# A change to a kernel

A Trainium2 kernel in raw Bass for eight cores. Each change is traced through the code before it is run; then its result is given, and at the end why.

## The inputs

From the reference program:

~~~python
kernel_name = 'mk_recurrent_d1_jaxref_2048_2f44d8'
def setup_inputs(seed: int = 0):
    np.random.seed(seed)
    _w = jnp.asarray
    def _L0_attn_setup():
        import jax, jax.numpy as jnp
        import numpy as np
        B, L, D, H = (2, 2048, 2048, 16)
        DH = D // H
        EPS = 1e-05
        def _delta_rule(q, k, v, beta):
            def step(S, inp):
                qt, kt, vt, bt = inp
                v_pred = jnp.einsum('bhk,bhkv->bhv', kt, S)
                delta = (vt - v_pred) * bt[..., None]
                S = S + kt[..., None] * delta[:, :, None, :]
                ot = jnp.einsum('bhk,bhkv->bhv', qt, S)
                return (S, ot)
            xs = (q.transpose(2, 0, 1, 3), k.transpose(2, 0, 1, 3), v.transpose(2, 0, 1, 3), beta.transpose(2, 0, 1))
            S0 = jnp.zeros(q.shape[:2] + (q.shape[-1], v.shape[-1]), q.dtype)
            _, o = jax.lax.scan(step, S0, xs)
            return o.transpose(1, 2, 0, 3)
        key = jax.random.key(seed)
        ks = jax.random.split(key, 6)
        s = 0.02
        return {'hidden_states': jax.random.normal(ks[0], (B, L, D), jnp.float32), 'Wq': jax.random.normal(ks[1], (D, D), jnp.float32) * s, 'Wk': jax.random.normal(ks[2], (D, D), jnp.float32) * s, 'Wv': jax.random.normal(ks[3], (D, D), jnp.float32) * s, 'Wb': jax.random.normal(ks[4], (D, H), jnp.float32) * s, 'o_norm_weight': jnp.ones((DH,), jnp.float32), 'Wo': jax.random.normal(ks[5], (D, D), jnp.float32) * s}
    _L0_attn_in = _L0_attn_setup()
    def _L0_ffn_setup():
        import jax, jax.numpy as jnp
        import numpy as np
        H = 2048
        E = 16
        K = 4
        I = 1408
        IS = 1408 * 2
        B, S = (1, 1024)
        key = jax.random.key(seed)
        ks = jax.random.split(key, 9)
        scale = 0.02
        return {'hidden_states': jax.random.normal(ks[0], (B, S, H), dtype=jnp.float32), 'gate_w': jax.random.normal(ks[1], (E, H), dtype=jnp.float32) * scale, 'w_gate': jax.random.normal(ks[2], (E, H, I), dtype=jnp.float32) * scale, 'w_up': jax.random.normal(ks[3], (E, H, I), dtype=jnp.float32) * scale, 'w_down': jax.random.normal(ks[4], (E, I, H), dtype=jnp.float32) * scale, 'sw_gate': jax.random.normal(ks[5], (H, IS), dtype=jnp.float32) * scale, 'sw_up': jax.random.normal(ks[6], (H, IS), dtype=jnp.float32) * scale, 'sw_down': jax.random.normal(ks[7], (IS, H), dtype=jnp.float32) * scale}
    _L0_ffn_in = _L0_ffn_setup()
    _d = {
        "L0_attn_hidden_states": _L0_attn_in["hidden_states"],
        "L0_attn_Wq": _L0_attn_in["Wq"],
        "L0_attn_Wk": _L0_attn_in["Wk"],
        "L0_attn_Wv": _L0_attn_in["Wv"],
        "L0_attn_Wb": _L0_attn_in["Wb"],
        "L0_attn_o_norm_weight": _L0_attn_in["o_norm_weight"],
        "L0_attn_Wo": _L0_attn_in["Wo"],
        "L0_ffn_gate_w": _L0_ffn_in["gate_w"],
        "L0_ffn_w_gate": _L0_ffn_in["w_gate"],
        "L0_ffn_w_up": _L0_ffn_in["w_up"],
        "L0_ffn_w_down": _L0_ffn_in["w_down"],
        "L0_ffn_sw_gate": _L0_ffn_in["sw_gate"],
        "L0_ffn_sw_up": _L0_ffn_in["sw_up"],
        "L0_ffn_sw_down": _L0_ffn_in["sw_down"],
    }
    _x0 = _d["L0_attn_hidden_states"]
    _d["L0_attn_hidden_states"] = jax.random.normal(jax.random.fold_in(jax.random.key(seed), 1), (4, 2048, 2048), dtype=_x0.dtype)
    del _x0
    return _d
~~~

## The kernel

This version passes the check below. Parts that the changes do not touch are left out, as marked.

~~~python
import numpy as np
import ml_dtypes
import concourse.bass as bass
import concourse.bacc as bacc
import concourse.mybir as mybir
from concourse.bass_utils import run_bass_kernel_spmd
from contextlib import ExitStack
F32 = mybir.dt.float32
BF16 = mybir.dt.bfloat16
U8 = mybir.dt.uint8
I32 = mybir.dt.int32
U32 = mybir.dt.uint32
# ... lines 13 to 15 left out
D = 2048
KC = 16
# ... lines 18 to 20 left out
NCH = 8
HG = 8
NE = 16
FI = 1408
NI = 11
FS = 2816
KB = 1024
NSH = 22
NT = 16
NIT = 2 * NT
# ... lines 31 to 33 left out
def build():
    nc = bacc.Bacc("TRN2", target_bir_lowering=False)
    dr = lambda name, shape, dt=F32, kind="ExternalInput": nc.dram_tensor(name, shape, dt, kind=kind).ap()
    x_own = dr("x_own", [TOK, D])
    x_pre = dr("x_pre", [TOK, D])
    wq = dr("wq", [H, 128, KC, 128])
    wkv_d = dr("wkv", [2, 4, 128, KC, 512])
    wbg_d = dr("wbg", [128, KC, 32])
    gam_d = dr("gam", [DH, 1])
    wo_d = dr("wo", [4, 128, H, 512])
    w_gate = dr("w_gate", [NE, NI, 128, KC, 128])
    w_up = dr("w_up", [NE, NI, 128, KC, 128])
    w_down = dr("w_down", [NE, HB, 128, NI, 512])
    sw_gate = dr("sw_gate", [NSH, 128, KC, 128])
    sw_up = dr("sw_up", [NSH, 128, KC, 128])
    sw_down = dr("sw_down", [HB, 2, 128, NI, 512])
    cst = dr("cst", [128, 5 * 128], BF16)
    fconst = dr("fconst", [128, 24], F32)
# ... lines 52 to 58 stand in the diff
    out_d = dr("out", [TOK, D], F32, kind="ExternalOutput")
    ctx = ExitStack()
    EN = ctx.enter_context
# ... lines 62 to 68 stand in the diff
        def cv(off_kb, dt, shape):
            n = int(np.prod(shape)) * (2 if dt == BF16 else 4)
            off = int(off_kb * KB)
            ap = ar[:, off:off + n].bitcast(dt)
            if len(shape) == 2:
                return ap.rearrange("p (a b) -> p a b", a=shape[0])
            if len(shape) == 3:
                return ap.rearrange("p (a b c) -> p a b c", a=shape[0], b=shape[1])
            if len(shape) == 4:
                return ap.rearrange("p (a b c d) -> p a b c d", a=shape[0], b=shape[1], c=shape[2])
            return ap
        wkv = [cv(16 * i, BF16, (KC, 512)) for i in range(5)]
# ... lines 81 to 89 left out
        MTG = [cv(156 + 4 * i, BF16, (HG, 2, 128)) for i in range(2)]
# ... lines 91 to 94 left out
        S = cv(172, F32, (HG, 128))
        Sbf = [cv(176 + 2 * i, BF16, (HG, 128)) for i in range(2)]
        oraw = cv(180, BF16, (HG, 128))
        ob = cv(182, BF16, (HG, 128))
        oTs = [cv(184 + 2 * i, BF16, (HG * 128,)) for i in range(2)]
# ... lines 100 to 106 stand in the diff
        xbuf = [cv(104 + 8 * i, F32, (D,)) for i in range(3)]
        xnrow = [cv(128 + 4 * i, BF16, (D,)) for i in range(2)]
        junk = cv(136, BF16, (D,))
        xnst = [cv(140 + 4 * i, BF16, (KC, 128)) for i in range(2)]
        fill = cv(148, I32, (512,))
        ebeta = cv(150, F32, (NT, NE))
        bscr = [cv(151 + i, F32, (NT * NE,)) for i in range(3)]
# ... lines 114 to 127 left out
        selc = cv(34.75, BF16, (NCH, NE))
        cum = cv(35, BF16, (NCH + 1, NE))
        oneh = cv(36, F32, (32, NE))
        prod = cv(38, F32, (32, NE))
        cntf = cv(40, F32, (NE,))
        tabs = cv(199, I32, (NE, NCH, 4))
        cnts = cv(201, I32, (NE, 12))
        tabrow = cv(201.75, I32, (32, 4))
        rowidx = cv(202.25, I32, (32,))
        a_sb = cv(0, BF16, (NI, TOK))
# ... lines 138 to 152 stand in the diff
        kss, kx, ky, kt_s, krs = (col(n, HG) for n in ("kss", "kx", "ky", "kt_s", "krs"))
        oss, ox, oy, ot_s, ors = (col(n, HG) for n in ("oss", "ox", "oy", "ot_s", "ors"))
        qe = [col("qe0", HG), col("qe1", HG)]
        PS = EN(nc.psum_tensor("PS", [128, 4096], F32)).ap()
        bank = [PS[:, b * 512:(b + 1) * 512] for b in range(8)]
# ... lines 158 to 167 left out
        consts_in = sem("consts_in")
        x_in = [sem("x_in%d" % i) for i in range(3)]
        ln_stat, ln_sq, ln_var, ln_y0, ln_xn, ln_tr, ln_evd, ln_eva = (sem(n) for n in (
            "ln_stat", "ln_sq", "ln_var", "ln_y0", "ln_xn", "ln_tr", "ln_evd", "ln_eva"))
        bg_mm, bg_ev, be_exp, be_dve, be_out = (sem(n) for n in ("bg_mm", "bg_ev", "be_exp", "be_dve", "be_out"))
        xt_st = [sem("xt_st0"), sem("xt_st1")]
        xn_st = [sem("xn_st0"), sem("xn_st1")]
        w_in = [sem("w_in%d" % i) for i in range(5)]
        wq_in = [sem("wq_in%d" % i) for i in range(3)]
        xt_in = [sem("xt_in%d" % i) for i in range(3)]
        qx_in = sem("qx_in")
        x_mm = [sem("x_mm0"), sem("x_mm1")]
        x_ev = [sem("x_ev0"), sem("x_ev1")]
        a_mm, sq_mm, mt_mm, g_mm, ks_mm, tr_mm, ku_mm = (sem(n) for n in ("a_mm", "sq_mm", "mt_mm", "g_mm", "ks_mm", "tr_mm", "ku_mm"))
        mask_ev, g1_ev, mev, mtev, gev, r_ev, u_ev, s_ev, sbf_ev = (sem(n) for n in (
            "mask_ev", "g1_ev", "mev", "mtev", "gev", "r_ev", "u_ev", "s_ev", "sbf_ev"))
        k_sq, k_x, k_sh, k_y0, k_nw, k_rs, kb_ev, v_sc = (sem(n) for n in (
            "k_sq", "k_x", "k_sh", "k_y0", "k_nw", "k_rs", "kb_ev", "v_sc"))
# ... lines 186 to 192 stand in the diff
        rt_dve, rt_d4, rt_exp, rt_cum, rt_pos, rt_rows, rt_cnt = (sem(n) for n in (
            "rt_dve", "rt_d4", "rt_exp", "rt_cum", "rt_pos", "rt_rows", "rt_cnt"))
        fill_set, fill_st, tab_sc, tab_in = sem("fill_set"), sem("fill_st"), sem("tab_sc"), sem("tab_in")
        g_in = [sem("g_in%d" % i) for i in range(5)]
        u_in = [sem("u_in%d" % i) for i in range(5)]
        dn_in = [sem("dn_in%d" % i) for i in range(3)]
        xnT_in = sem("xnT_in")
        xg_in = [sem("xg_in%d" % i) for i in range(NCH)]
        xt_mm, xt_act, xt_dve = sem("xt_mm"), sem("xt_act"), sem("xt_dve")
        gu_mm, silu_out, a_out, dn_mm, y_act, y_dve = (sem(n) for n in (
# ... lines 203 to 214 stand in the diff
        NOWN = lambda it: NCH * (it // NT) + it % NT - NCH
        NQ = lambda kind, it: NT * (it // NT) + 2 * (it % NT) + (1 if kind == "qb" else 0)
        def own(it):
            return 0 <= it < NIT and it % NT >= NCH
        def pre(it):
            return 0 <= it < NIT and it % NT < NCH
        def bank_uses():
            uses = []
            for it in range(-1, NIT + 1):
                n, c = it + 1, it - 1
                if n < NIT:
                    uses.append(("kl", n))
                if own(c):
                    uses.append(("ol", c))
                if n < NIT:
                    uses.append(("kh", n))
                if pre(it):
                    uses.append(("qa", it))
                if own(it):
                    uses.append(("pl", it))
                if own(c):
                    uses.append(("oh", c))
                if n < NIT:
                    uses.append(("vl", n))
                if pre(it):
                    uses.append(("qb", it))
                if own(it):
                    uses += [("ph", it), ("nq", it)]
                if n < NIT:
                    uses.append(("vh", n))
                if own(c):
                    uses.append(("ot", c))
                if n < NIT:
                    uses.append(("kt", n))
# ... lines 249 to 251 left out
        xbank = lambda kind, it: bank[use[kind, it] % 2]
# ... lines 253 to 256 left out
        def bank_read(e, kind, it):
            u = use[kind, it]
            e.wait_ge(x_ev[u % 2], u // 2 + 1)
# ... lines 260 to 371 left out
        def pe_nq(t, it):
            bank_free(t, "nq", it)
            t.wait_ge(qsq_ev, NOWN(it) + 1)
# ... lines 375 to 377 left out
        def pe_o(t, kind, c):
# ... lines 379 to 383 left out
            for h in range(4):
                dst = xbank(kind, c)[:, h * 128:(h + 1) * 128]
# ... lines 386 to 388 left out
        def pe_ot(t, c):
            bank_free(t, "ot", c)
            t.wait_ge(ob_ev, NOWN(c) + 1)
            for h in range(HG):
                ins = t.transpose(xbank("ot", c).bitcast(BF16)[:, h * 128:(h + 1) * 128], ob[:, h, :], ident)
            ins.then_inc(x_mm[use["ot", c] % 2], 1)
        def pe_iteration(t, it):
# ... lines 396 to 409 left out
            if own(c):
# ... lines 411 to 417 left out
            if pre(it):
                pe_q(t, "qa", it, 0)
            if own(it):
# ... lines 421 to 423 left out
            if own(c):
                pe_o(t, "oh", c)
            if pre(it):
                pe_q(t, "qa", it, 1)
# ... lines 428 to 433 left out
            if pre(it):
                pe_q(t, "qb", it, 0)
            if own(it):
# ... lines 437 to 439 left out
            if pre(it):
                pe_q(t, "qb", it, 1)
            if own(it):
                pe_nq(t, it)
            if nxt:
                pe_proj(t, "vh", n, 0)
# ... lines 446 to 449 left out
            if nxt:
                pe_proj(t, "vh", n, 1)
            if cur:
                pe_step(t, it, 6)
            if own(c):
# ... lines 455 to 457 left out
        def pe_wo(t):
            for b in range(2):
                t.wait_ge(x_ev[b], (N_USE + 1 - b) // 2)
            t.wait_ge(mev, 6 * NIT)
            t.wait_ge(u_ev, NIT)
            for nb in range(4):
# ... lines 464 to 475 stand in the diff
                        pe_route(t)
        def pe_route(t):
            t.wait_ge(rt_cum, 1)
            for tt in range(NCH):
                t.matmul(bank[7][:, tt * 16:(tt + 1) * 16], maskP, selc[:, tt, :], start=True, stop=False)
                t.matmul(bank[7][:, tt * 16:(tt + 1) * 16], ones, cum[:, tt, :], start=False, stop=True)
            t.matmul(bank[7][:, 128:144], ones, cum[:, NCH, :], start=True, stop=True).then_inc(rt_pos, 1)
        def pe_xt(t, e):
            f = (e - 1) % 2
            for q in range(NCH):
# ... lines 486 to 491 left out
                elif e:
                    t.wait_ge(a_out, NI * e - (1 if q < 2 else 0))
                for c in range(KC):
                    ins = t.transpose(pairB[(2 + q + 2 * f) % 4][:, c * 128:(c + 1) * 128],
                                      xg[q][:, c * 128:(c + 1) * 128], ident)
                ins.then_inc(xt_mm, 1)
        def pe_gu(t, e, i, n0, n1):
            f = e % 2
            n = NI * e + i
            sl, st = n % 5, (i + f) % 2
            t.wait_ge(g_in[sl], 16 * (n // 5 + 1))
            t.wait_ge(u_in[sl], 16 * (n // 5 + 1))
# ... lines 504 to 508 left out
            for w, kg in ((wgsl[sl], 0), (wusl[sl], 2)):
# ... lines 510 to 519 left out
            ins.then_inc(gu_mm, 1)
        def pe_down(t, e, wj):
            f = e % 2
            t.wait_ge(a_out, NI * (e + 1))
            for hb in range(HB):
                d = HB * e + hb
                t.wait_ge(dn_in[d % 3], 16 * (d // 3 + 1))
                for j in range(NCH):
                    if hb:
                        if j % 2 == 0:
                            t.wait_ge(y_act, 16 * e + 4 * (hb - 1) + j // 2 + 1)
                        else:
                            t.wait_ge(y_dve, 16 * e + 4 * (hb - 1) + j // 2 + 1)
                    elif e + 1 < NE:
                        if j in (0, 4):
                            t.wait_ge(xt_act, 4 * (e + 1) + 3 + j // 4)
                        if j in (2, 6):
                            t.wait_ge(xt_dve, 4 * (e + 1) + 3 + j // 4)
                    for ic in range(NI):
                        ins = t.matmul(bank[(4 + j + 4 * f) % 8].shape_from_register(wj[j]),
                                       a_sb[:, ic, j * 128:(j + 1) * 128],
# ... lines 541 to 562 stand in the diff
            t.wait_ge(xnT_in, 16)
            for i in range(NSH):
                pe_gu(t, NE, i, None, None)
            t.wait_ge(a_out, NI * NE + NSH)
            for hb in range(HB):
                for half in range(2):
                    d = HB * NE + 2 * hb + half
                    t.wait_ge(dn_in[d % 3], 16 * (d // 3 + 1))
                    for tt in range(NCH):
                        if hb and half == 0:
                            t.wait_ge(f_tot, NCH * (hb - 1) + tt + 1)
                        for ic in range(NI):
                            ins = t.matmul(bank[tt], a_sh[half][:, ic, tt * 128:(tt + 1) * 128], wdsl[d % 3][:, ic, :],
                                           start=(half == 0 and ic == 0), stop=(half == 1 and ic == NI - 1))
# ... lines 577 to 580 left out
        def pe_program(t):
# ... lines 582 to 588 left out
            for it in range(-1, NIT + 1):
# ... lines 590 to 592 left out
        def dv_ln_stat(v, r):
# ... lines 594 to 597 left out
            v.tensor_reduce(mean_c[:, m:m + 1], xbuf[x], AX.X, ALU.add).then_inc(ln_stat, 1)
            v.wait_ge(ln_stat, 8 * r + 1)
            v.tensor_scalar_mul(mean_c[:, m:m + 1], mean_c[:, m:m + 1], 1.0 / D).then_inc(ln_stat, 1)
            v.wait_ge(ln_stat, 8 * r + 2)
            v.scalar_tensor_tensor(var_c[:, m:m + 1], mean_c[:, m:m + 1], -1.0, mean_c[:, m:m + 1],
                                   ALU.mult, ALU.mult).then_inc(ln_stat, 1)
            v.wait_ge(ln_stat, 8 * r + 3)
            v.wait_ge(ln_sq, r + 1)
            v.scalar_tensor_tensor(var_c[:, m:m + 1], ssum_c[:, m:m + 1], 1.0 / D, var_c[:, m:m + 1],
                                   ALU.mult, ALU.add).then_inc(ln_stat, 1)
            v.wait_ge(ln_stat, 8 * r + 4)
            v.tensor_scalar(var_c[:, m:m + 1], var_c[:, m:m + 1], 1e-5, None, ALU.add).then_inc(ln_var, 1)
            v.wait_ge(ln_y0, r + 1)
            v.wait_ge(ln_var, r + 1)
            v.scalar_tensor_tensor(tmp_c[:, m:m + 1], var_c[:, m:m + 1], -0.5, rstd_c[:, m:m + 1],
                                   ALU.mult, ALU.mult).then_inc(ln_stat, 1)
            v.wait_ge(ln_stat, 8 * r + 5)
            v.tensor_tensor(tmp_c[:, m:m + 1], tmp_c[:, m:m + 1], rstd_c[:, m:m + 1], ALU.mult).then_inc(ln_stat, 1)
            v.wait_ge(ln_stat, 8 * r + 6)
            v.scalar_tensor_tensor(rstd_c[:, m:m + 1], tmp_c[:, m:m + 1], 1.5, rstd_c[:, m:m + 1],
                                   ALU.add, ALU.mult).then_inc(ln_stat, 1)
            v.wait_ge(ln_stat, 8 * r + 7)
            v.scalar_tensor_tensor(nmb_c[:, m:m + 1], mean_c[:, m:m + 1], -1.0, rstd_c[:, m:m + 1],
                                   ALU.mult, ALU.mult).then_inc(ln_stat, 1)
# ... lines 622 to 627 left out
        def dv_bg(v, r):
            v.wait_ge(bg_mm, r + 1)
            v.tensor_copy(blg[:, r, :], bank[4 + r % 2][:, 0:32]).then_inc(bg_ev, 1)
        def dv_beta(v):
            xx, yy, tt = bscr[0], bscr[1], bscr[2]
            v.wait_ge(be_exp, 1)
            v.tensor_scalar(xx, ebeta, 1.0, 1e30, ALU.add, ALU.min).then_inc(be_dve, 1)
# ... lines 635 to 637 left out
            v.tensor_scalar(yy.bitcast(I32), yy.bitcast(I32), -1, MAGIC, ALU.mult, ALU.add).then_inc(be_dve, 1)
            for k in range(3):
                v.wait_ge(be_dve, 3 * k + 3)
                v.scalar_tensor_tensor(tt, xx, -0.5, yy, ALU.mult, ALU.mult).then_inc(be_dve, 1)
                v.wait_ge(be_dve, 3 * k + 4)
                v.tensor_tensor(tt, tt, yy, ALU.mult).then_inc(be_dve, 1)
# ... lines 644 to 646 left out
        def dv_masks(v, it):
            v.wait_ge(a_mm, it + 1)
            v.tensor_tensor(Mb[0], Mps, bc(maskLn), ALU.mult).then_inc(mask_ev, 1)
            v.tensor_tensor(MTG[0][:, :, 0, :], Mps, bc(maskUn), ALU.mult).then_inc(mask_ev, 1)
            v.wait_ge(mask_ev, 2 * it + 2)
            v.tensor_tensor(MTG[1][:, :, 1, :], MTG[0][:, :, 0, :], bc(ident), ALU.add).then_inc(g1_ev, 1)
        def dv_state(v, c):
# ... lines 654 to 656 left out
            else:
                v.tensor_tensor(S, S, Gps, ALU.add).then_inc(s_ev, 1)
        def dv_g(v, it, j):
# ... lines 660 to 664 left out
            dst = Gf if j == 6 else MTG[(j + 1) % 2][:, :, 1, :]
            v.tensor_tensor(dst, Gps, MTG[j % 2][:, :, 1, :], ALU.add).then_inc(gev, 1)
        def dv_k_y0(v, n):
# ... lines 668 to 670 left out
            v.tensor_scalar(kx, kss, 1e-24, None, ALU.add).then_inc(k_x, 1)
# ... lines 672 to 674 left out
            v.tensor_scalar(ky.bitcast(I32), ky.bitcast(I32), -1, MAGIC, ALU.mult, ALU.add).then_inc(k_y0, 1)
        def dv_o_y0(v, c):
            no = NOWN(c)
            v.wait_ge(o_sq, 2 * no + 2)
            bank_read(v, "nq", c)
            if no:
                v.wait_ge(o_rs, no)
            v.scalar_tensor_tensor(ox, oss, 1.0 / DH, qe[c % 2], ALU.mult, ALU.add).then_inc(o_x, 1)
            v.wait_ge(o_x, no + 1)
            v.tensor_scalar(oy.bitcast(I32), ox.bitcast(I32), 1, None, ALU.logical_shift_right).then_inc(o_sh, 1)
            v.wait_ge(o_sh, no + 1)
            v.tensor_scalar(oy.bitcast(I32), oy.bitcast(I32), -1, MAGIC, ALU.mult, ALU.add).then_inc(o_y0, 1)
        def dv_kb(v, n):
# ... lines 688 to 690 left out
            v.tensor_tensor(kb[n % 3], kraw, krs.unsqueeze(2).broadcast_to([128, HG, 128]), ALU.mult).then_inc(kb_ev, 1)
        def dv_v(v, kind, n):
            h0 = 0 if kind == "vl" else 4
            g = n // NT
            bank_read(v, kind, n)
            v.tensor_tensor(vb[n % 2][:, h0:h0 + 4, :], vb[n % 2][:, h0:h0 + 4, :],
                            sqb[:, n % NT, g * HG + h0:g * HG + h0 + 4].unsqueeze(2).broadcast_to([128, 4, 128]),
                            ALU.mult).then_inc(v_sc, 1)
        def dv_p(v, kind, it):
            h0 = 0 if kind == "pl" else 4
            bank_full(v, kind, it)
            v.tensor_tensor(P[:, h0:h0 + 4, :], xbank(kind, it).rearrange("p (a b) -> p a b", a=4),
                            maskP.unsqueeze(1).broadcast_to([128, 4, 128]), ALU.mult
                            ).then_inc(x_ev[use[kind, it] % 2], 1)
        def dv_iteration(v, it):
            n, c = it + 1, it - 1
            nxt, cur, prev = n < NIT, 0 <= it < NIT, c >= 0
# ... lines 708 to 713 left out
            if own(it):
# ... lines 715 to 721 left out
            if own(it):
                dv_p(v, "ph", it)
            if own(c):
# ... lines 725 to 727 left out
            if own(it):
                bank_full(v, "nq", it)
                v.tensor_scalar(qe[it % 2], xbank("nq", it)[:, 0:HG], 1e-24, 1e-5 * DH, ALU.add, ALU.mult
# ... lines 731 to 740 left out
                v.tensor_tensor(R, vb[it % 2], Tps, ALU.subtract).then_inc(r_ev, 1)
            if own(c):
                v.wait_ge(o_rs, NOWN(c) + 1)
                v.tensor_tensor(ob, oraw, ors.unsqueeze(2).broadcast_to([128, HG, 128]), ALU.mult).then_inc(ob_ev, 1)
            if cur:
# ... lines 746 to 754 stand in the diff
                v.tensor_copy(kT[n % 2].rearrange("p a b -> p (a b)"), xbank("kt", n).bitcast(BF16)
                              ).then_inc(x_ev[use["kt", n] % 2], 1)
                dv_v(v, "vh", n)
        def dv_route(v):
            for tt in range(NCH):
                v.max(top8[:, tt, :], blg[:, NCH + tt, 16:32]).then_inc(rt_dve, 1)
                v.wait_ge(rt_dve, 2 * tt + 1)
                v.max_index(idx8[:, tt, :], top8[:, tt, :], blg[:, NCH + tt, 16:32]).then_inc(rt_dve, 1)
# ... lines 763 to 766 left out
            v.tensor_tensor(oneh, idxf.rearrange("p a b -> p (a b)").unsqueeze(2).broadcast_to([128, 32, NE]),
                            fc[:, 8:24].unsqueeze(1).broadcast_to([128, 32, NE]), ALU.is_equal).then_inc(rt_dve, 1)
            v.memset(cum[:, 0, :], 0.0).then_inc(rt_dve, 1)
            v.wait_ge(rt_dve, 19)
            with nc.allow_low_precision("whole numbers below 9 are exact"):
                v.tensor_reduce(selc, oneh.rearrange("p (t j) e -> p t e j", j=4), AX.X, ALU.add).then_inc(rt_dve, 1)
            for tt in range(NCH):
                v.wait_ge(rt_dve, 20 + tt)
                ins = v.tensor_tensor(cum[:, tt + 1, :], cum[:, tt, :], selc[:, tt, :], ALU.add)
                if tt < NCH - 1:
# ... lines 777 to 780 left out
            v.tensor_reduce(esum, e4, AX.X, ALU.add).then_inc(rt_dve, 1)
# ... lines 782 to 784 left out
            v.tensor_tensor(tabrow[:, :, 2].bitcast(F32).rearrange("p (a b) -> p a b", b=4), e4,
                            esum.unsqueeze(2).broadcast_to([128, NCH, 4]), ALU.mult).then_inc(rt_dve, 1)
            v.wait_ge(rt_pos, 1)
            v.tensor_tensor(prod.rearrange("p (t j) e -> p t j e", j=4), oneh.rearrange("p (t j) e -> p t j e", j=4),
                            bank[7][:, 0:128].rearrange("p (t e) -> p t e", e=NE).unsqueeze(2).broadcast_to([128, NCH, 4, NE]),
                            ALU.mult).then_inc(rt_dve, 1)
            v.tensor_copy(cntf, bank[7][:, 128:144]).then_inc(rt_dve, 1)
            v.wait_ge(rt_dve, 32)
            v.tensor_reduce(pos4, prod, AX.X, ALU.add).then_inc(rt_dve, 1)
            v.wait_ge(rt_dve, 33)
            v.tensor_scalar(posi, pos4, -1.0, None, ALU.add).then_inc(rt_dve, 1)
# ... lines 796 to 800 left out
            v.tensor_tensor(lo7, lo7, hi7, ALU.add).then_inc(rt_dve, 1)
            v.wait_ge(rt_dve, 38)
            v.tensor_tensor(rowidx, lo7, e8i.rearrange("p a b -> p (a b)"), ALU.add).then_inc(rt_rows, 1)
            v.tensor_scalar(cnts[0:1, :, 0], cntf[0:1, :], 1.0, 512.0, ALU.max, ALU.min).then_inc(rt_dve, 1)
            v.tensor_scalar(pos4[0:1, 0:16], cntf[0:1, :], -512.0, 1.0, ALU.add, ALU.max).then_inc(rt_dve, 1)
            v.wait_ge(rt_dve, 40)
            v.tensor_scalar(cnts[0:1, :, 1], pos4[0:1, 0:16], 512.0, None, ALU.min).then_inc(rt_dve, 1)
            for j in range(NCH):
                v.tensor_scalar(prod[0:1, j, :], cntf[0:1, :], 128.0 * j, 511.0, ALU.is_gt, ALU.mult).then_inc(rt_dve, 1)
            v.wait_ge(rt_dve, 49)
            v.tensor_scalar(cnts[0:1, :, 2:10], prod[0:1, 0:8, :].rearrange("p j e -> p e j"), 1.0, None,
                            ALU.add).then_inc(rt_cnt, 1)
        def dv_moe(v):
            for e in range(NE + 1):
                sh = e == NE
# ... lines 816 to 818 left out
                for i in range(NSH if sh else NI):
                    n = NI * e + i
                    f = e % 2
                    dst = a_sh[i // NI]
                    v.wait_ge(silu_out, n + 1)
                    v.tensor_tensor(dst[:, i % NI, :].rearrange("p (k n) -> p k n", k=2),
                                    tmp_sb[n % 2].rearrange("p (k n) -> p k n", k=2),
                                    quad[(i + f) % 2][:, 2:4, :], ALU.mult).then_inc(a_out, 1)
                if sh:
                    continue
                if e + 1 < NE:
                    for q in range(NCH):
                        dv_tr(v, e + 1, q)
                for hb in range(HB):
                    d = HB * e + hb
                    if d >= 2:
                        v.wait_ge(y_sc[d % 2], 128 * (d // 2))
                    for j in range(1, NCH, 2):
                        v.wait_ge(dn_mm, NCH * d + j + 1)
                        v.tensor_scalar(ysb[d % 2][:, j, :], bank[(4 + j + 4 * f) % 8], tabs[:, e, j, 2:3].bitcast(F32), None,
                                        ALU.mult).then_inc(y_dve, 1)
# ... lines 840 to 845 left out
                          pairB[(2 + q + 2 * f) % 4].rearrange("p (c t) -> p c t", c=KC)).then_inc(xt_dve, 1)
        def dv_final(v):
            for hb in range(HB):
                for tt in range(NCH):
                    k = NCH * hb + tt
# ... lines 851 to 857 stand in the diff
                    v.wait_ge(f_mul, k + 1)
                    v.tensor_tensor(y[:, 0, :], y[:, 3, :], xf[k % 3], ALU.add).then_inc(f_sum, 1)
        def dv_program(v):
            v.wait_ge(consts_in, CONSTS)
            dv_ln_stat(v, 0)
# ... lines 863 to 870 left out
            for it in range(-1, NIT + 1):
# ... lines 872 to 902 left out
        def ac_k(a, kind, n):
# ... lines 904 to 907 left out
            a.copy(kraw[:, h0:h0 + 4, :], xbank(kind, n).rearrange("p (a b) -> p a b", a=4)).then_inc(x_ev[use[kind, n] % 2], 1)
            if n:
                a.wait_ge(k_x, n)
            bank_read(a, kind, n)
# ... lines 912 to 914 left out
        def ac_o(a, kind, c):
            h0 = 0 if kind == "ol" else 4
            bank_full(a, kind, c)
            if NOWN(c):
                a.wait_ge(ob_ev, NOWN(c))
                a.wait_ge(o_x, NOWN(c))
            a.copy(oraw[:, h0:h0 + 4, :], xbank(kind, c).rearrange("p (a b) -> p a b", a=4)).then_inc(x_ev[use[kind, c] % 2], 1)
# ... lines 922 to 925 left out
        def ac_q(a, kind, it):
            idx = NQ(kind, it) % 16
            bank_full(a, kind, it)
            a.copy(q_sb[:, idx % 8, (idx // 8) * 512:(idx // 8 + 1) * 512], xbank(kind, it)).then_inc(x_ev[use[kind, it] % 2], 1)
# ... lines 930 to 973 left out
        def ac_wo(a):
            for k in range(32):
                a.wait_ge(wo_mm, k + 1)
                if k >= 4:
                    a.wait_ge(s_st[k % 4], 16 * (k // 4))
                a.copy(sst[k % 4], bank[k % 6]).then_inc(wo_ev, 1)
# ... lines 980 to 988 left out
        def ac_moe(a):
            ac_tr(a, 0)
            for e in range(NE + 1):
                sh = e == NE
                f = e % 2
                for i in range(NSH if sh else NI):
                    n = NI * e + i
                    a.wait_ge(gu_mm, n + 1)
# ... lines 997 to 1004 left out
                for hb in range(HB):
                    d = HB * e + hb
                    if d >= 2:
                        a.wait_ge(y_sc[d % 2], 128 * (d // 2))
                    for j in range(0, NCH, 2):
                        a.wait_ge(dn_mm, NCH * d + j + 1)
                        a.activation(ysb[d % 2][:, j, :], bank[(4 + j + 4 * f) % 8], AF.Copy,
                                     scale=tabs[:, e, j, 2:3].bitcast(F32)).then_inc(y_act, 1)
            for k in range(HB * NCH):
                y = yl[k % 3]
                a.wait_ge(f_tot, k + 1)
                a.activation(y[:, 2, :], y[:, 1, :], AF.Silu).then_inc(f_silu, 1)
        def ac_program(a):
# ... lines 1018 to 1026 left out
            for sl in range(2):
                a.wait_ge(xt_st[sl], 16 * NCH)
                a.wait_ge(xn_st[sl], 16 * NCH // 2)
            for it in range(-1, NIT + 1):
# ... lines 1031 to 1050 left out
        def sp_xt(s, n):
            if n >= 3:
                bank_read(s, "vh", n - 3)
            s.dma_start(out=xt[n % 3].rearrange("p c t -> p (c t)"), in_=xt_d[n % NT]).then_inc(xt_in[n % 3], 16)
        def sp_qx(s, b):
            if b:
                bank_read(s, "qb", NT * ((b - 1) // 2) + 4 * ((b - 1) % 2) + 3)
            r0 = NCH + 4 * (b % 2)
            s.dma_start(out=qx.rearrange("p a c t -> p a (c t)"), in_=xt_d[r0:r0 + 4].rearrange("a p n -> p a n")).then_inc(qx_in, 16)
# ... lines 1060 to 1070 stand in the diff
            for n in range(3):
                sp_xt(s, n)
            s.wait_ge(be_out, 1)
# ... lines 1074 to 1090 stand in the diff
                s.wait_ge(wo_ev, k + 1)
                s.dma_start(out=s_d[tt * 128:(tt + 1) * 128, nb * 512:(nb + 1) * 512], in_=sst[k % 4]).then_inc(s_st[k % 4], 16)
        def sp_program(s):
            sp_ln(s)
            sp_attention(s)
            sp_s(s)
            s.wait_ge(xt_mm, NCH * NE)
# ... lines 1098 to 1112 stand in the diff
                    sp_out(s, k - 2)
            sp_out(s, HB * NCH - 2)
# ... lines 1115 to 1120 stand in the diff
            s.dma_start(out=out_d[tt * 128:(tt + 1) * 128, hb * 512:(hb + 1) * 512], in_=yl[sl][:, 0, :]).then_inc(out_st[sl], 16)
        def gp_w(g, piece):
            if piece >= 5:
                kinds = ("kl", "kh", "vl", "vh")
                bank_read(g, kinds[(piece - 5) % 4], NT * ((piece - 5) // 4) + NT - 1)
            for half in range(2):
                g.dma_start(out=wkv[piece % 5][:, 8 * half:8 * half + 8, :], in_=wkv_d[piece // 4, piece % 4][:, 8 * half:8 * half + 8, :]
                            ).then_inc(w_in[piece % 5], 16)
        def gp_wq(g, idx):
            if idx >= 3:
                it = NT * ((idx - 3) // 16) + ((idx - 3) % 16) // 2
                bank_read(g, "qa" if (idx - 3) % 2 == 0 else "qb", it)
            g.dma_start(out=wqs[idx % 3], in_=wq[HG * (idx // 16) + idx % 8]).then_inc(wq_in[idx % 3], 16)
        def gp_newton(g, x, y, t, y0_ready, steps, base):
            g.wait_ge(*y0_ready)
            for k in range(3):
                if k:
                    g.wait_ge(steps, base + 4 * k)
                g.tensor_tensor(t, x, y, ALU.mult).then_inc(steps, 1)
                g.wait_ge(steps, base + 4 * k + 1)
                g.tensor_tensor(t, t, y, ALU.mult).then_inc(steps, 1)
                g.wait_ge(steps, base + 4 * k + 2)
                g.tensor_scalar(t, t, -0.5, 1.5, ALU.mult, ALU.add).then_inc(steps, 1)
                g.wait_ge(steps, base + 4 * k + 3)
                g.tensor_tensor(y, y, t, ALU.mult).then_inc(steps, 1)
            g.wait_ge(steps, base + 12)
        def gp_k_rs(g, n):
# ... lines 1148 to 1151 left out
            g.tensor_tensor(krs, ky, sqb[:, n % NT, gg * HG:(gg + 1) * HG], ALU.mult).then_inc(k_rs, 1)
        def gp_o_rs(g, c):
            no = NOWN(c)
            gp_newton(g, ox, oy, ot_s, (o_y0, no + 1), o_nw, 12 * no)
            if no:
                g.wait_ge(ob_ev, no)
            g.tensor_copy(ors, oy).then_inc(o_rs, 1)
        def gp_attention(g):
            for it in range(-1, NIT + 1):
                n, c = it + 1, it - 1
                if own(it):
                    bank_read(g, "qb", NT * (it // NT) + 7)
                    if NOWN(it):
                        bank_read(g, "nq", NT * ((NOWN(it) - 1) // NCH) + NCH + (NOWN(it) - 1) % NCH)
                    tsl = slice((it % NCH) * 128, (it % NCH + 1) * 128)
                    g.tensor_tensor(qsq, q_sb[:, :, tsl], q_sb[:, :, tsl], ALU.mult).then_inc(qsq_ev, 1)
# ... lines 1168 to 1170 left out
                if n < NIT:
                    gp_k_rs(g, n)
                if own(c):
# ... lines 1174 to 1188 left out
            for nb in range(1, 4):
                gp_wo(g, nb)
        def gp_wo(g, nb):
            if nb == 0:
                bank_read(g, "vh", NT - 1)
            else:
                bank_read(g, ("kl", "kh", "vl")[nb - 1], NIT - 1)
            for half in range(2):
                g.dma_start(out=wkv[WO_SLOT[nb]][:, 8 * half:8 * half + 8, :], in_=wo_d[nb][:, 8 * half:8 * half + 8, :]
                            ).then_inc(wo_in[nb], 16)
# ... lines 1199 to 1204 left out
        def gp_gu(g, e, i):
            n = NI * e + i
            if n >= 5:
                g.wait_ge(gu_mm, n - 4)
            wg2, wu2 = (w_gate[e, i], w_up[e, i]) if e < NE else (sw_gate[i], sw_up[i])
            g.dma_start(out=wgsl[n % 5], in_=wg2).then_inc(g_in[n % 5], 16)
            g.dma_start(out=wusl[n % 5], in_=wu2).then_inc(u_in[n % 5], 16)
        def gp_wd(g, e, hb):
            d = HB * e + hb
            if d >= 3:
                g.wait_ge(dn_mm, NCH * (d - 2))
            g.dma_start(out=wdsl[d % 3], in_=w_down[e, hb]).then_inc(dn_in[d % 3], 16)
        def gp_wdsh(g, m):
            d = HB * NE + m
            if m < 3:
                g.wait_ge(dn_mm, NCH * (d - 2))
            elif m % 2:
                g.wait_ge(sh_half, (m - 3) // 2 + 1)
# ... lines 1223 to 1230 stand in the diff
                                     in_offset=bass.IndirectOffsetOnAxis(ap=tabs[:, e, q, 0:1], axis=0),
                                     bounds_check=TOK - 1, oob_is_err=False).then_inc(xg_in[q], 16)
        def gp_scatter(g, e, hb):
            d = HB * e + hb
            for j in range(NCH):
# ... lines 1236 to 1239 left out
                g.indirect_dma_start(out=yb_d[hb], out_offset=bass.IndirectOffsetOnAxis(ap=tabs[:, e, j, 1:2], axis=0),
                                     in_=ysb[d % 2][:, j, :], in_offset=None,
                                     bounds_check=4 * TOK - 1, oob_is_err=False).then_inc(y_sc[d % 2], 16)
        def gp_program(g):
            g.dma_start(out=csb, in_=cst).then_inc(consts_in, 16)
            g.dma_start(out=gam_sb, in_=gam_d).then_inc(consts_in, 16)
# ... lines 1246 to 1257 left out
            bank_read(g, "ot", NIT - 1)
            for i in range(5):
                gp_gu(g, 0, i)
            gp_tab(g)
            g.wait_ge(tab_sc, 16 * 32)
            g.dma_start(out=tabs, in_=tab_d.rearrange("(p r) c -> p (r c)", p=128)).then_inc(tab_in, 16)
# ... lines 1264 to 1280 stand in the diff
                    gp_gu(g, e + 1, i)
                for hb in range(HB):
                    gp_scatter(g, e, hb)
                    d = HB * e + hb + 3
                    if d < HB * NE:
# ... lines 1286 to 1306 stand in the diff
                pe_program(t)
            @blk.vector
            def _(v):
                dv_program(v)
            @blk.scalar
# ... lines 1312 to 1330 left out
def kernel(**inputs):
# ... lines 1332 to 1343 left out
    wkv = np.empty((2, 4, 128, KC, 512), dtype=np.float32)
    for g in range(2):
        for p in range(4):
            w = wk if p < 2 else wv
            n0 = 1024 * g + 512 * (p % 2)
            wkv[g, p] = w[:, n0:n0 + 512].reshape(KC, 128, 512).transpose(1, 0, 2)
    wq = np.ascontiguousarray(wq.reshape(KC, 128, H, 128).transpose(2, 1, 0, 3))
    wo = np.ascontiguousarray(wo.reshape(H, 128, 4, 512).transpose(2, 1, 0, 3))
    wbg = np.ascontiguousarray(np.concatenate([wb.reshape(KC, 128, H), gate_w.T.reshape(KC, 128, NE)], axis=2).transpose(1, 0, 2))
# ... lines 1353 to 1360 left out
    up_rows = lambda w, nb: np.ascontiguousarray(w.reshape(-1, KC, 128, nb, 128).transpose(0, 3, 2, 1, 4))
    dn_rows = lambda w, nb: np.ascontiguousarray(w.reshape(-1, nb, NI, 128, HB, 512).transpose(0, 4, 1, 3, 2, 5))
# ... lines 1363 to 1384 left out
~~~

## The check

Each version is built for the chip and then run in the instruction-level simulator with its race detector on. The run must end, and the outputs must be finite and agree with the reference within bounds. A version can fail by a data race, a semaphore race, a deadlock, NaN or inf, wrong values, a read of memory that it has not written, or a refusal by the build. The simulator fills memory that was never written with NaN and refuses most reads of bytes that still belong to an earlier tile.

## Change 1, to the kernel above

~~~diff
--- before.py
+++ after.py
@@ -52,7 +52,7 @@
     ticonst = dr("ticonst", [128, 32, 4], I32)
     xn_d = dr("xn_d", [TOK, D], BF16, "Internal")
     xt_d = dr("xt_d", [NT, 128, D], BF16, "Internal")
-    ot_d = dr("ot_d", [2, NCH, 128, HG * 128], BF16, "Internal")
+    ot_d = dr("ot_d", [NCH, 128, HG * 128], BF16, "Internal")
     s_d = dr("s_d", [TOK, D], BF16, "Internal")
     tab_d = dr("tab_d", [128 * 128, 4], I32, "Internal")
     yb_d = [dr("yb_d%d" % hb, [4 * TOK, 512], F32, "Internal") for hb in range(HB)]
@@ -62,7 +62,7 @@
     with ctx:
         sb = lambda name, shape, dt: EN(nc.sbuf_tensor(name, shape, dt)).ap()
         sem = lambda name: EN(nc.semaphore(name))
-        ar = sb("ar", [128, 203 * KB], U8)
+        ar = sb("ar", [128, 205 * KB], U8)
         csb = sb("csb", [128, 5 * 128], BF16)
         gam_sb = sb("gam_sb", [DH, 1], F32)
         fc = sb("fc", [128, 24], F32)
@@ -100,7 +100,8 @@
         qsq = cv(188, BF16, (HG, 128))
         sqb = cv(191, F32, (NT, NE))
         blg = cv(192, F32, (NT, 32))
-        ow = cv(80, BF16, (NCH, 2, HG, 128))
+        ow0 = [cv(104 + 2 * i, BF16, (HG, 128)) for i in range(NCH)]
+        ow1 = [cv(o, BF16, (HG, 128)) for o in (80, 82, 84, 86, 88, 90, 184, 186)]
         sst = [cv(195 + i, BF16, (512,)) for i in range(4)]
         WO_SLOT = (3, 4, 0, 1)
         PIECE = {"kl": 0, "kh": 1, "vl": 2, "vh": 3}
@@ -138,15 +139,17 @@
         ysb = [cv(22 + 16 * i, F32, (NCH, 512)) for i in range(2)]
         tmp_sb = [cv(54 + 2 * i, BF16, (TOK,)) for i in range(2)]
         xgT = cv(58, BF16, (KC, TOK))
-        xg = [cv(112 + 4 * i, BF16, (D,)) for i in range(NCH)]
+        xg = [cv(o, BF16, (D,)) for o in (120, 124, 128, 132, 136, 140, 112, 116)]
         wgsl = [cv(144 + 4 * i, BF16, (KC, 128)) for i in range(5)]
         wusl = [cv(164 + 4 * i, BF16, (KC, 128)) for i in range(5)]
         wdsl = [cv(o, BF16, (NI, 512)) for o in (184, 90, 101)]
         xnT = cv(112, BF16, (NCH, KC, 128))
         a_sh = [a_sb, cv(58, BF16, (NI, TOK))]
         yl = [cv(112 + 8 * i, F32, (4, 512)) for i in range(3)]
+        ye = [cv(o, F32, (4, 512)) for o in (90, 98, 184)]
+        ysum = [cv(o, F32, (512,)) for o in [22 + 2 * i for i in range(16)] + [80 + 2 * i for i in range(5)] + [195, 197, 203]]
         xf = [cv(136 + 2 * i, F32, (512,)) for i in range(3)]
-        sf = [cv(195 + i, BF16, (512,)) for i in range(3)]
+        sf = [cv(144 + i, BF16, (512,)) for i in range(3)]
         col = lambda name, n: sb(name, [128, n], F32)
         mean_c, ssum_c, var_c, tmp_c, rstd_c, nmb_c = (col(n, 2) for n in (
             "mean_c", "ssum_c", "var_c", "tmp_c", "rstd_c", "nmb_c"))
@@ -186,7 +189,7 @@
         o_sq, o_x, o_sh, o_y0, o_nw, o_rs, ob_ev, qsq_ev = (sem(n) for n in (
             "o_sq", "o_x", "o_sh", "o_y0", "o_nw", "o_rs", "ob_ev", "qsq_ev"))
         ot_st = [sem("ot_st0"), sem("ot_st1")]
-        ow_in = [sem("ow_in%d" % i) for i in range(NCH)]
+        ow_in = sem("ow_in")
         wo_in = [sem("wo_in%d" % i) for i in range(4)]
         wo_mm, wo_ev = sem("wo_mm"), sem("wo_ev")
         s_st = [sem("s_st%d" % i) for i in range(4)]
@@ -203,12 +206,14 @@
             "gu_mm", "silu_out", "a_out", "dn_mm", "y_act", "y_dve"))
         y_sc = [sem("y_sc0"), sem("y_sc1")]
         sh_half, sh_mm = sem("sh_half"), sem("sh_mm")
+        ye_in = [sem("ye_in%d" % i) for i in range(3)]
         yl_in = [sem("yl_in%d" % i) for i in range(3)]
         xs_in = [sem("xs_in%d" % i) for i in range(3)]
         f_pair, f_ysum, f_tot, f_silu, f_mul, f_sum = (sem(n) for n in (
             "f_pair", "f_ysum", "f_tot", "f_silu", "f_mul", "f_sum"))
         out_st = [sem("out_st%d" % i) for i in range(3)]
         CONSTS = 80
+        NSUM = len(ysum)
         Y_ALL = 128 * 2 * NE
         NKU = lambda it: it - it // NT
         NKS = lambda it: it - it // NT - 1
@@ -464,12 +469,12 @@
                 t.wait_ge(wo_in[nb], 32)
                 for tt in range(NCH):
                     k = nb * NCH + tt
-                    if nb == 0:
-                        t.wait_ge(ow_in[tt], 32)
+                    if k == 0:
+                        t.wait_ge(ow_in, 16 * NCH)
                     if k >= 6:
                         t.wait_ge(wo_ev, k - 5)
                     for h in range(H):
-                        ins = t.matmul(bank[k % 6], ow[:, tt, h // HG, h % HG, :], wkv[WO_SLOT[nb]][:, h, :],
+                        ins = t.matmul(bank[k % 6], (ow0 if h < HG else ow1)[tt][:, h % HG, :], wkv[WO_SLOT[nb]][:, h, :],
                                        start=(h == 0), stop=(h == H - 1))
                     ins.then_inc(wo_mm, 1)
                     if k == 7:
@@ -541,22 +546,25 @@
                                        wdsl[d % 3][:, ic, :].shape_from_register(wj[j]),
                                        start=(ic == 0), stop=(ic == NI - 1))
                     ins.then_inc(dn_mm, 1)
+        def pe_width(t, e, k):
+            sr = t.shape_register(10 * (e % 2) + k)
+            n = t.value_load(cnts[0:1, e, k:k + 1], min_val=1, max_val=512)
+            t.move_shape([sr], [[(1, n)]])
+            return sr
         def pe_moe(t):
             t.wait_ge(wo_ev, 32)
             t.wait_ge(rt_cnt, 1)
             t.wait_ge(rt_rows, 1)
+            following = [pe_width(t, 0, k) for k in range(10)]
             pe_xt(t, 0)
             for e in range(NE):
-                widths = []
-                for k in range(10):
-                    sr = t.shape_register(10 * (e % 2) + k)
-                    n = t.value_load(cnts[0:1, e, k:k + 1], min_val=1, max_val=512)
-                    t.move_shape([sr], [[(1, n)]])
-                    widths.append(sr)
+                widths, following = following, []
                 t.wait_ge(xt_act, 4 * (e + 1))
                 t.wait_ge(xt_dve, 4 * (e + 1))
                 for i in range(NI):
                     pe_gu(t, e, i, widths[0], widths[1])
+                    if i < 10 and e + 1 < NE:
+                        following.append(pe_width(t, e + 1, i))
                 if e + 1 < NE:
                     pe_xt(t, e + 1)
                 pe_down(t, e, widths[2:])
@@ -746,9 +754,19 @@
                 dv_g(v, it, 6)
             if own(c):
                 bank_full(v, "ot", c)
-                if NOWN(c) >= 2:
-                    v.wait_ge(ot_st[NOWN(c) % 2], 16 * (NOWN(c) // 2))
-                v.tensor_scalar(oTs[NOWN(c) % 2], xbank("ot", c).bitcast(BF16), gam_sb[:, 0:1], None, ALU.mult
+                no = NOWN(c)
+                if no < NCH:
+                    dst = oTs[no % 2]
+                    if no >= 2:
+                        v.wait_ge(ot_st[no % 2], 16 * (no // 2))
+                else:
+                    dst = ow1[no - NCH].rearrange("p h t -> p (h t)")
+                    if no == NCH:
+                        bank_read(v, "qa", NT + 7)
+                        bank_read(v, "qb", NT + 7)
+                        for sl in range(2):
+                            v.wait_ge(ot_st[sl], 16 * NCH // 2)
+                v.tensor_scalar(dst, xbank("ot", c).bitcast(BF16), gam_sb[:, 0:1], None, ALU.mult
                                 ).then_inc(x_ev[use["ot", c] % 2], 1)
             if nxt:
                 bank_full(v, "kt", n)
@@ -851,7 +869,9 @@
                     y = yl[k % 3]
                     v.wait_ge(sh_mm, k + 1)
                     v.wait_ge(f_ysum, k + 1)
-                    v.tensor_tensor(y[:, 1, :], y[:, 0, :], bank[tt], ALU.add).then_inc(f_tot, 1)
+                    if 3 <= k < NSUM:
+                        v.wait_ge(out_st[k % 3], 16 * (k // 3))
+                    v.tensor_tensor(y[:, 1, :], ysum[k] if k < NSUM else y[:, 0, :], bank[tt], ALU.add).then_inc(f_tot, 1)
                     v.wait_ge(f_silu, k + 1)
                     v.wait_ge(xs_in[k % 3], 32 * (k // 3 + 1))
                     v.tensor_tensor(y[:, 3, :], y[:, 2, :], sf[k % 3], ALU.mult).then_inc(f_mul, 1)
@@ -1060,11 +1080,14 @@
         def sp_ot(s, c):
             no = NOWN(c)
             bank_read(s, "ot", c)
-            s.dma_start(out=ot_d[c // NT, c % NT - NCH], in_=oTs[no % 2]).then_inc(ot_st[no % 2], 16)
-        def sp_ow(s, tt):
-            for g in range(2):
-                s.wait_ge(ot_st[tt % 2], 16 * ((NCH * g + tt) // 2 + 1))
-                s.dma_start(out=ow[:, tt, g, :, :].rearrange("p h t -> p (h t)"), in_=ot_d[g, tt]).then_inc(ow_in[tt], 16)
+            s.dma_start(out=ot_d[no], in_=oTs[no % 2]).then_inc(ot_st[no % 2], 16)
+        def sp_ow(s):
+            bank_read(s, "qa", NT + 7)
+            bank_read(s, "qb", NT + 7)
+            for sl in range(2):
+                s.wait_ge(ot_st[sl], 16 * NCH // 2)
+            for tt in range(NCH):
+                s.dma_start(out=ow0[tt].rearrange("p h t -> p (h t)"), in_=ot_d[tt]).then_inc(ow_in, 16)
         def sp_attention(s):
             for r in range(2):
                 s.wait_ge(xt_st[r], 16 * 8)
@@ -1074,17 +1097,16 @@
             sp_qx(s, 0)
             for it in range(NIT + 1):
                 n, c = it + 1, it - 1
-                if own(c):
+                if own(c) and c < NT:
                     sp_ot(s, c)
+                if it == NT + 8:
+                    sp_ow(s)
                 if n + 2 < NIT and it >= 0:
                     sp_xt(s, n + 2)
                 if it % NT == 3 and it < NIT:
                     sp_qx(s, 2 * (it // NT) + 1)
                 if it == 7:
                     sp_qx(s, 2)
-            bank_read(s, "vh", NIT - 1)
-            for tt in range(NCH):
-                sp_ow(s, tt)
         def sp_s(s):
             for k in range(32):
                 nb, tt = k // NCH, k % NCH
@@ -1098,15 +1120,20 @@
             s.dma_start(out=xnT.rearrange("p a c t -> p a (c t)"), in_=xt_d[NCH:NT].rearrange("a p n -> p a n")).then_inc(xnT_in, 16)
             for sl in range(4):
                 s.wait_ge(s_st[sl], 16 * 8)
-            s.wait_ge(gu_mm, NI * NE + NSH)
             s.wait_ge(y_sc[0], Y_ALL)
             s.wait_ge(y_sc[1], Y_ALL)
+            for k in range(NSUM):
+                if k >= 3:
+                    s.wait_ge(f_ysum, k - 2)
+                sp_y(s, k, ye[k % 3], ye_in[k % 3])
+            s.wait_ge(gu_mm, NI * NE + NSH)
             for k in range(HB * NCH):
                 hb, tt, sl = k // NCH, k % NCH, k % 3
                 rows, cols = slice(tt * 128, (tt + 1) * 128), slice(hb * 512, (hb + 1) * 512)
                 if k >= 3:
                     s.wait_ge(out_st[sl], 16 * (k // 3))
-                s.dma_start(out=yl[sl], in_=yb_d[hb].rearrange("(t j) n -> t j n", j=4)[rows]).then_inc(yl_in[sl], 16)
+                if k >= NSUM:
+                    sp_y(s, k, yl[sl], yl_in[sl])
                 s.dma_start(out=xf[sl], in_=x_own[rows, cols]).then_inc(xs_in[sl], 16)
                 s.dma_start(out=sf[sl], in_=s_d[rows, cols]).then_inc(xs_in[sl], 16)
                 if k >= 2:
@@ -1115,6 +1142,9 @@
             sp_out(s, HB * NCH - 1)
             for sl in range(3):
                 s.wait_ge(out_st[sl], 16 * ((HB * NCH - 1 - sl) // 3 + 1))
+        def sp_y(s, k, dst, landed):
+            rows = slice(k % NCH * 128, (k % NCH + 1) * 128)
+            s.dma_start(out=dst, in_=yb_d[k // NCH].rearrange("(t j) n -> t j n", j=4)[rows]).then_inc(landed, 16)
         def sp_out(s, k):
             hb, tt, sl = k // NCH, k % NCH, k % 3
             s.wait_ge(f_sum, k + 1)
@@ -1223,8 +1253,8 @@
             else:
                 g.wait_ge(sh_mm, NCH * ((m - 3) // 2 + 1))
             g.dma_start(out=wdsl[d % 3], in_=sw_down[m // 2, m % 2]).then_inc(dn_in[d % 3], 16)
-        def gp_gather(g, e):
-            for q in range(NCH):
+        def gp_gather(g, e, tiles):
+            for q in tiles:
                 if e:
                     g.wait_ge(xt_mm, NCH * (e - 1) + q + 1)
                 g.indirect_dma_start(out=xg[q], out_offset=None, in_=xn_d,
@@ -1264,17 +1294,17 @@
             g.wait_ge(tab_in, 16)
             for sl in range(2):
                 g.wait_ge(xn_st[sl], 16 * NCH // 2)
-                g.wait_ge(ot_st[sl], 16 * NCH)
-            gp_gather(g, 0)
+            gp_gather(g, 0, range(6))
+            g.wait_ge(wo_mm, 32)
+            gp_gather(g, 0, (6, 7))
             gp_wd(g, 0, 0)
-            g.wait_ge(wo_mm, 32)
             gp_wd(g, 0, 1)
             gp_wd(g, 0, 2)
             for e in range(NE):
                 for i in range(5, 8):
                     gp_gu(g, e, i)
                 if e + 1 < NE:
-                    gp_gather(g, e + 1)
+                    gp_gather(g, e + 1, range(NCH))
                 for i in range(8, NI):
                     gp_gu(g, e, i)
                 for i in range(5):
@@ -1286,21 +1316,24 @@
                         gp_wd(g, d // HB, d % HB)
             for i in range(5, NSH):
                 gp_gu(g, NE, i)
+                for k in range(2 * (i - 5), min(2 * (i - 4), NSUM)):
+                    gp_sum(g, k, ye[k % 3], (ye_in[k % 3], 16 * (k // 3 + 1)), ysum[k])
+            g.wait_ge(f_ysum, NSUM)
             for m in range(3):
                 gp_wdsh(g, m)
             for hb in range(HB):
                 if hb + 1 < HB:
                     gp_wdsh(g, 2 * hb + 3)
-                for tt in range(NCH):
-                    k = NCH * hb + tt
-                    y = yl[k % 3]
-                    g.wait_ge(yl_in[k % 3], 16 * (k // 3 + 1))
-                    g.tensor_tensor(y[:, 0, :], y[:, 0, :], y[:, 1, :], ALU.add).then_inc(f_pair, 1)
-                    g.tensor_tensor(y[:, 2, :], y[:, 2, :], y[:, 3, :], ALU.add).then_inc(f_pair, 1)
-                    g.wait_ge(f_pair, 2 * k + 2)
-                    g.tensor_tensor(y[:, 0, :], y[:, 0, :], y[:, 2, :], ALU.add).then_inc(f_ysum, 1)
+                for k in range(max(NCH * hb, NSUM), NCH * (hb + 1)):
+                    gp_sum(g, k, yl[k % 3], (yl_in[k % 3], 16 * (k // 3 - (NSUM - 1 - k % 3) // 3)), yl[k % 3][:, 0, :])
                 if hb + 1 < HB and 2 * hb + 4 < 2 * HB:
                     gp_wdsh(g, 2 * hb + 4)
+        def gp_sum(g, k, y, landed, dst):
+            g.wait_ge(*landed)
+            g.tensor_tensor(y[:, 0, :], y[:, 0, :], y[:, 1, :], ALU.add).then_inc(f_pair, 1)
+            g.tensor_tensor(y[:, 2, :], y[:, 2, :], y[:, 3, :], ALU.add).then_inc(f_pair, 1)
+            g.wait_ge(f_pair, 2 * k + 2)
+            g.tensor_tensor(dst, y[:, 0, :], y[:, 2, :], ALU.add).then_inc(f_ysum, 1)
         with nc.Block() as blk:
             @blk.tensor
             def _(t):
~~~

### Trace

1. The diff in order.
- `ot_d` loses its group axis.
- `ar` grows from 203 to 205 KiB.
- `ow` (80..112) becomes `ow0` (104..120) and `ow1` (80..92, 184..188).
- `xg` is permuted within 112..144. `ye` and `ysum` are new, and `sf` moves to 144.
- `ow_in` becomes one semaphore, and `ye_in` and `NSUM` are added.
- `pe_wo` reads the two new lists. `pe_width` loads widths one expert ahead.
- The `ot` evacuation writes `ow1` for the second group.
- `dv_final` takes `ysum[k]` for early k.
- `sp_ot` and `sp_ow` change. SP loads `ye` early through `sp_y`.
- The first gather is split around `wo_mm`, and two `ot_st` waits go. `gp_sum` runs among the shared weight loads.

2. Space. Is 205 KiB too much? The Trainium skill's SBUF page gives about 208 KiB usable, so 3072 bytes remain. Printed tensors beside `ar`: `csb` 1280, `gam_sb` 4, `fc` 96, six columns of two floats 48, ten of eight floats 320, two `qe` 64. That is 1812 bytes. Rounding each small one up to 32 bytes gives 1280+32+96+192+320+64 = 1984. Either fits, unless left-out lines allocate about 1 KiB more with `sb`. `ysum[23]` ends at 203+2 = 205 KiB, exactly the new end.

3. `ot_d` and `ow0`. `NOWN` gives 0..7 for it = 8..15 and 8..15 for it = 24..31. `if own(c) and c < NT` stores only 0..7, so each `ot_st` reaches 4*16 = 64. `sp_ow` waits `16 * NCH // 2` = 64 on both, then issues eight loads; `ow_in` ends at 128, and PE waits `16 * NCH` = 128. With only the full total waited on, mixed DMA completions do no harm. Any remaining wait for 128 on `ot_st`? The Pool wait for `16 * NCH` is removed, so no hang there.

4. Is 104..120 free at it = 24? The lines placing `wqs`, `xt`, `qx` and `q_sb` are left out. `qx` is last filled by `sp_qx(3)` at it = 19, and `sp_ow` waits for evacuation of ("qa", 23) and ("qb", 23), the last q projections. Those banks are evacuated after their matmuls finish reading `qx` and `wqs`. The sizes, 16 KiB for `qx` and 12 KiB for `wqs`, equal the 16 KiB and 12 KiB taken over at 104 and 80. The printed facts give no conflict, but the placement cannot be confirmed. SP stalling here cannot block PE: `xt` tile 26 was issued at it = 23, and q work at 23 needs nothing later.

5. `ow1`. At no = 8 (c = 24) DVE waits for qa and qb of 23 and both `ot_st` at 64. It then writes slots 80..92 for no = 8..13, and 184, 186 for 14, 15. The last two are `oTs[0]` and `oTs[1]`, whose four stores each have landed. Operand shape is `[128, 1024]` BF16 from the same PSUM view. PE no longer waits on a DMA for these: is the last one visible? `pe_wo` starts with `t.wait_ge(x_ev[b], (N_USE + 1 - b) // 2)`, covering every bank use including ("ot", 31), whose evacuation is the write. Group and tile match: h < 8 reads `ow0[tt]`, h >= 8 reads `ow1[tt]`.

6. What overwrites `ow` early? `wgsl`/`wusl` occupy 144..184, below `ow1[6]`. Gather tiles 0..5 are at 120..144, above `ow0`; tiles 6 and 7 (112..120) lie in `ow0` and follow `g.wait_ge(wo_mm, 32)`. `wdsl[0]` (184..195) covers `ow1[6:8]`, and `gp_wd(g, 0, 0)` now follows that wait too. `wdsl[1]` overlaps `ow1[5]` and also follows. The removed Pool wait on `ot_st` protected the old `oTs` source and old 184 load; its replacement is stronger. For 120..144, `bank_read(g, "ot", NIT - 1)` still stands before the gathers. `xgT` at 58..90 is written after PE transposes that follow `pe_wo` in PE order.
Does the moved wait hang? `wo_mm` 32 needs `wo_in`, `ow_in`, ACT copies and SP stores, all issued without Pool's later work.

7. `pe_width`. `cnts` is complete at `rt_cnt` before the first load. For e, trips i = 0..9 of 11 load k = 0..9 of e+1 into `10 * ((e+1) % 2) + k`. These share parity with e-1, whose `pe_down` precedes `pe_gu(e, 0)` in PE program order. Each shape user precedes the overwrite in that stream. The Trainium skill does not say when a queued matmul takes its shape register; what is printed places at least one whole `pe_gu` between. `following` has ten entries when it becomes `widths`; e = 15 loads none, and the shared part passes `None`.

8. `ye` and `ysum`. NSUM = 16+5+3 = 24. SP waits both `y_sc` at 4096 (32 d's per slot times 128) before the first `ye` load. All scatters landed means all expert down products finished, so `ysb` 22..54, `xgT` tail 80..90 and `wdsl` slots are dead. `ye` is 90..98, 98..106, 184..192; shared down weights wait for `g.wait_ge(f_ysum, NSUM)`. `a_sh[1]` is 58..80, below 80. `ysum[21]` and `[22]` at 195..199 reuse `sst`, and SP has waited all `s_st`. `tabs` starts at 199. Pool reaches these writes through `ye_in`, so ordering carries over.

9. Trips of the sums. i = 5 does k = 0, 1; i = 10 does 10, 11; i = 16 does 22, 23; i = 17 gives an empty range. SP reloads slot k%3 after `f_ysum` k-2, meaning sum k-3 finished. `ye_in` targets 16*(k//3+1) match. Could Pool block PE for ever? The sums need SP, which needs `xt_mm`, the `xnT` load issue, `s_st` and `y_sc`; none needs shared gate products, because `gu_mm` is waited for after the `ye` loop. No cycle. `f_pair` targets 2k+2 stay sequential.

10. The remaining eight sums. For hb 0..2 the range is empty; hb = 3 does 24..31. `yl_in`: k = 24 gives 8-7 = 1, k = 26 gives 8-7 = 1, k = 27 gives 9-7 = 2, k = 31 gives 10-7 = 3, matching the loads in each slot. Pool issues pieces 3..7 before these, each behind `sh_half`/`sh_mm`, which PE reaches from `f_tot` of k < 24 without these Pool sums.

11. `dv_final`. For k = 0, `yl[0]` overlies `xnT`; `sh_mm` follows all shared gate products. For k = 3 DVE waits `out_st[0]` 16, and at k = 23 `out_st[2]` 112; stores k-3 are issued by SP after `f_sum`, so no loop. For k >= 24 SP waited `out_st` before `sp_y`. Silu of k-3 was waited through `f_silu` before `y[:, 1, :]` is rewritten. `y[:, 0, :]` is written by the final add before its store. `sf` at 144..147 lies in `wgsl[0]` and is loaded after all `gu_mm`.

12. No fault follows from the printed lines. The riskiest accesses are the evacuations into `ow1` and the `ow0` load while attention still runs, closed by the waits on qa/qb 23 and `ot_st`, with the hidden placement as the residual doubt. A pass is forecast.

Verdict before the run: it passes the check (chance of passing: 85 in 100).

### Result

The version passed the check. It also gave the right result on a Trainium2 chip.

## Why change 1 passed

A near version failed with a data race:

~~~text
RaceCondition: Single-core race (core 0)
WRITE(ar) without proper synchronization with prior op READ(ar) which is Pool instruction #1933, but this WRITE is only synchronized with Pool instructions through #1932. The current op is SDMA packets on SWDGE queue 0 (qPoolDynamic) engines 0,1,2,3,4,5,6,7,8,9,10,11,12,13,14,15 (#1197 on engine 0).
Prior Instruction I-48710 :  PL TensorTensor wait:S[f_pair]>=48 out=[dt.float32@ar_set+51968:[[52480, 128], [1, 512]]] in=[dt.float32@ar_set+47104:[[52480, 128], [1, 512]], dt.float32@ar_set+48128:[[52480, 128], [1, 512]]] op=AluOpType.add  update:S[f_ysum]++1
[cut]
~~~

From that version to this one:

~~~diff
--- before.py
+++ after.py
@@ -1319,4 +1319,5 @@
                 for k in range(2 * (i - 5), min(2 * (i - 4), NSUM)):
                     gp_sum(g, k, ye[k % 3], (ye_in[k % 3], 16 * (k // 3 + 1)), ysum[k])
+            g.wait_ge(f_ysum, NSUM)
             for m in range(3):
                 gp_wdsh(g, m)
~~~

The easiest place to break is the reuse of 184..195 KiB by Pool itself. `ye[2]` lies at 184..192 and `wdsl[0]` at 184..195. The last early sum, k = 23, reads `ye[2]`, and `gp_wdsh(g, 2)` then has d = 66, so it fills `wdsl[0]` by DMA.

The near version lacked only `g.wait_ge(f_ysum, NSUM)`. Its message names the read: wait `f_pair` >= 48 = 2*23+2, inputs at elements 47104 and 48128 (184 and 188 KiB), output at 51968 (203 KiB, `ysum[23]`). The write is a Pool-queue DMA whose address is not printed; `gp_wdsh(g, 2)` is the likely one.

That DMA was ordered only through Pool #1932, likely the second pair add, which the `f_pair` wait covers. The read is #1933. The DMA's own `g.wait_ge(dn_mm, NCH * (d - 2))` asks for 512 and speaks of PE only.

The rule comes from the message, and the Trainium skill's GPSIMD page agrees: an instruction's completion gates what waits on its semaphore and does not hold back the next Pool instruction. With the wait at 24, the add that increments `f_ysum` last has finished before any shared down-weight load is issued. Before the change the sums read `yl` at 112..136, outside every `wdsl` slot.

The trace in hindsight. The forecast was right. Step 8 decided it: it placed `ye` in the `wdsl` bytes and quoted `g.wait_ge(f_ysum, NSUM)` as what holds the shared loads back. It did not say why a wait is needed when adds and loads are both issued by Pool; the near run shows that.



Recounted: NSUM = 16+5+3 = 24, `y_sc` 32*128 = 4096, `yl_in` targets 1, 1, 2, 3 for k = 24, 26, 27, 31. Step 12 ranked another access as riskiest, so the near version's hazard was closed but not singled out.

Steps 2, 4 and 5 rested partly on left-out allocations, placements and `N_USE`. The result settles that 205 KiB fits and that the run showed no conflict there.

To carry over. When a change moves a Pool compute operand into a buffer that a later Pool-issued DMA fills, check for a wait that covers the last compute reader, or an explicit drain, before that DMA, because issue order on Pool does not show that the reader has finished.
